# A change to a kernel

A Trainium2 kernel in Tile for eight cores. Each change is traced through the code before it is run; then its result is given, and at the end why.

## The inputs

From the reference program:

~~~python
kernel_name = 'mk_conv_preact_d2_conv_nchw256_d268d0'
~~~

The reference program's inputs, by name, type and shape, before any split over the cores:

~~~text
x: bfloat16 [32, 256, 32, 32]
L0_conv_weight: bfloat16 [256, 256, 3, 3]
L0_conv_bias: bfloat16 [256]
L1_conv_w1: bfloat16 [64, 256]
L1_conv_bn_gamma: bfloat16 [64]
L1_conv_bn_beta: bfloat16 [64]
L1_conv_bn_mean: bfloat16 [64]
L1_conv_bn_var: bfloat16 [64]
L1_conv_w2: bfloat16 [784, 64]
L1_conv_b2: bfloat16 [784]
~~~

## The kernel

This version passes the check below.

~~~python
import numpy as np
import concourse.bass as bass
from concourse import mybir
from concourse import replica_groups as RG
from concourse.dve_ops import TENSOR_ADD_SAT
from concourse.libnrt import PhysicalAddress
BF = mybir.dt.bfloat16
F16 = mybir.dt.float16
F32 = mybir.dt.float32
AF = mybir.ActivationFunctionType
ALU = mybir.AluOpType
NI = 4
HW = 1024
RB, CB = 11, 4
NW = RB * CB
PS = 24
Q = 126
FMAX = 65504.0
def input_shard_spec():
    return {"x": (("core_a", "core_b", "hbm"), None, None, None)}
def weave(*streams):
    steps = [(p, n, g) for n, (g, ps) in enumerate(st for st in streams if st) for p in ps]
    for _, _, g in sorted(steps, key=lambda e: (e[0], e[1])):
        next(g, None)
def kernel(tc, ins, outs):
    nc = tc.nc
    out = outs[0]
    x = ins["x"]
    gmat = np.zeros((128, 128), np.float32)
    for c in range(128):
        gmat[c, (c // 8) * 8:(c // 8) * 8 + 8] = 1.0 / 8.0
    par = (np.arange(128) // 16) % 2
    const = np.concatenate([gmat, (par == 0)[:, None], (par == 1)[:, None], np.eye(128)], axis=1).astype(np.float32)
    const_d = nc.inline_tensor(const)
    with tc.tile_pool(name="land", bufs=1, space=bass.MemoryType.DRAM) as dpool, \
            tc.sbuf_pool(name="persist", bufs=1) as pp, \
            tc.sbuf_pool(name="work", bufs=2) as wk, \
            tc.psum_pool(name="ps_cv", bufs=2) as ps_cv, \
            tc.psum_pool(name="ps_gen", bufs=4) as ps_gen, \
            tc.psum_pool(name="ps_c", bufs=1) as ps_c:
        land = [dpool.tile([8, 256, HW], BF, name=f"land{i}") for i in range(NI)]
        xt = [pp.tile([128, 2, HW], BF, name=f"x{i}") for i in range(NI)]
        with tc.collective(replica_groups=[list(range(8))], shared_outs=[l[:] for l in land], sems=2 * NI + 2) as cc:
            def xload(i):
                nc.scalar.dma_start(out=xt[i][:], in_=x[i].rearrange("(h c) y w -> c h (y w)", h=2))
            cst = pp.tile([128, 258], F32, name="cst")
            wpool_cm = tc.sbuf_pool(name="wload", bufs=1)
            wpool = wpool_cm.__enter__()
            wraw = [wpool.tile([128, 2304], BF, name=f"wraw{i}") for i in range(2)]
            wq = [wpool.tile([128, 2304], F16, name=f"wq{i}") for i in range(2)]
            wv = ins["L0_conv_weight"]
            for h in range(2):
                nc.sync.dma_start(out=xt[0][:, h, :], in_=x[0, 128 * h:128 * h + 128].rearrange("c y w -> c (y w)"))
            nc.scalar.dma_start(out=cst[:], in_=const_d[:])
            for oh in range(2):
                nc.sync.dma_start(out=wraw[oh][:], in_=wv[oh * 128:(oh + 1) * 128].rearrange("o c i j -> o (c i j)"))
            w1raw = pp.tile([128, 256], BF, name="w1raw")
            w2raw = pp.tile([98, 8, 128], BF, name="w2raw")
            b2raw = pp.tile([16, 49], BF, name="b2raw")
            cbb = pp.tile([128, 2], BF, name="cbb")
            bnb = pp.tile([128, 4], BF, name="bnb")
            ae = [pp.tile([128, 2, 34, 2, 17], F16, name=f"ae{i}") for i in range(2)]
            V = [pp.tile([128, 2, 4, 34, 16], F16, name=f"V{i}") for i in range(2)]
            zpad = [pp.tile([128, 2, CB, 39, 14], BF, name=f"zpad{i}") for i in range(2)]
            yt = [pp.tile([128, CB, 33, 8], BF, name=f"yt{i}") for i in range(2)]
            wp = pp.tile([128, 16, 168], BF, name="wp")
            bp = pp.tile([16, 168], BF, name="bp")
            xw = [pp.tile([128, 3, 4, CB, 128], BF, name=f"xw{k}") for k in range(2)]
            with nc.allow_non_contiguous_dma(reason="small parameter loads"):
                nc.sync.dma_start(out=cbb[:], in_=ins["L0_conv_bias"].rearrange("(h c) -> c h", h=2))
                for d in range(2):
                    nc.sync.dma_start(out=w2raw[:, :, 64 * d:64 * d + 64],
                                      in_=ins["L1_conv_w2"].rearrange("(t r) o -> r t o", r=98))
                    nc.sync.dma_start(out=w1raw[64 * d:64 * d + 64, :], in_=ins["L1_conv_w1"][:, :])
                for d in range(2):
                    for n, nm in enumerate(("bn_gamma", "bn_beta", "bn_mean", "bn_var")):
                        nc.sync.dma_start(out=bnb[64 * d:64 * d + 64, n:n + 1],
                                          in_=ins["L1_conv_" + nm].rearrange("(c o) -> c o", o=1))
                nc.sync.dma_start(out=b2raw[:], in_=ins["L1_conv_b2"].rearrange("(g k) -> g k", g=16))
            for k in range(2):
                for r in (0, 33):
                    nc.gpsimd.memset(ae[k][:, :, r], 0.0)
                nc.gpsimd.memset(ae[k][:, :, 1:33, 1, 0:1], 0.0)
                nc.gpsimd.memset(ae[k][:, :, 1:33, 0, 0:1], 0.0)
                nc.gpsimd.memset(ae[k][:, :, 1:33, :, 16:17], 0.0)
            nc.gpsimd.memset(wp[:], 0.0)
            nc.gpsimd.memset(bp[:], 0.0)
            for k in range(2):
                for h in range(2):
                    nc.gpsimd.memset(zpad[k][:, h, :, 0:3], 0.0)
                    nc.gpsimd.memset(zpad[k][:, h, :, 35:39], 0.0)
                    nc.gpsimd.memset(zpad[k][:, h, 0, 3:35, 0:3], 0.0)
                    nc.gpsimd.memset(zpad[k][:, h, 3, 3:35, 11:14], 0.0)
                nc.gpsimd.memset(yt[k][:, :, 32, :], 0.0)
                nc.gpsimd.memset(xw[k][64:128, 1, 3], 0.0)
            gm = cst[:, 0:128]
            m0, m1 = cst[:, 128:129], cst[:, 129:130]
            idf = cst[:, 130:258]
            warmw = pp.tile([128, 512], BF, name="warmw")
            nc.vector.memset(warmw[:], 0.0)
            eps = pp.tile([128, 2], F32, name="eps")
            nc.vector.memset(eps[:, 0:1], 1e-5)
            nc.vector.memset(eps[:, 1:2], 0.25e-5)
            warm = pp.tile([128, 1], F32, name="warm")
            nc.scalar.activation(warm[:], eps[:, 0:1], AF.Sqrt)
            ident = pp.tile([128, 128], BF, name="ident")
            nc.vector.tensor_copy(ident[:], idf)
            idq = {}
            for v in (0.5, 0.25, -0.25):
                idq[v] = pp.tile([128, 128], F16, name=f"idq{len(idq)}")
                nc.vector.tensor_scalar(idq[v][:], idf, v, None, ALU.mult)
            cbias = pp.tile([128, 2], F32, name="cbias")
            def stats(src, tag, var_scale, eps_col, sc):
                st = wk.tile([128, 2, 2, 6], F32, name="st" + tag)
                mv = wk.tile([128, 2, 2], F32, name="mv" + tag)
                for h in range(2):
                    for k in range(2):
                        nc.vector.bn_stats(st[:, h, k, :], src[:, h, 512 * k:512 * k + 512])
                    yield
                for h in range(2):
                    nc.vector.bn_aggr(mv[:, h, :], st[:, h, :, :])
                sq = wk.tile([128, 2], F32, name="sq" + tag)
                nc.vector.tensor_tensor(sq[:], mv[:, :, 0], mv[:, :, 0], ALU.mult)
                nc.vector.tensor_tensor(mv[:, :, 1], mv[:, :, 1], sq[:], ALU.add)
                yield
                ps = ps_gen.tile([128, 512], F32, name="gen")
                nc.tensor.matmul(ps[:, 0:4], gm, mv[:].rearrange("p h s -> p (h s)"), start=True, stop=True)
                yield
                gv = wk.tile([128, 2, 2], F32, name="gv" + tag)
                nc.vector.tensor_copy(gv[:].rearrange("p h s -> p (h s)"), ps[:, 0:4])
                nc.vector.tensor_tensor(sq[:], gv[:, :, 0], gv[:, :, 0], ALU.mult)
                nc.vector.tensor_tensor(sq[:], gv[:, :, 1], sq[:], ALU.subtract)
                nc.vector.tensor_scalar(sq[:], sq[:], 0.0, None, ALU.max)
                nc.scalar.activation(sq[:], sq[:], AF.Sqrt, bias=eps[:, eps_col:eps_col + 1], scale=var_scale)
                yield
                nc.vector.reciprocal(sc[:, :, 0], sq[:])
                nc.vector.scalar_tensor_tensor(sc[:, :, 1], gv[:, :, 0], -1.0, sc[:, :, 0], ALU.mult, ALU.mult)
                yield
            U = [pp.tile([128, 24, 128], F16, name=f"U{oh}") for oh in range(2)]
            TAPS = (((0, 0.5),), ((0, 0.25), (1, 0.25), (2, 0.25)), ((0, 0.25), (1, -0.25), (2, 0.25)), ((2, 0.5),))
            combos = [(k, ch, i) for k in range(4) for ch in range(2) for i in range(3)]
            def clip_steps(oh):
                for q in range(2):
                    sl = slice(1152 * q, 1152 * q + 1152)
                    nc.vector.tensor_scalar(wq[oh][:, sl], wraw[oh][:, sl], FMAX, -FMAX, ALU.min, ALU.max)
            def prep_conv_w(oh):
                wvw = wq[oh][:].rearrange("o (c t) -> o c t", t=9)
                for n0 in range(0, 24, 4):
                    ps = ps_gen.tile([128, 4, 128], F32, name="gen")
                    for u in range(4):
                        k, ch, i = combos[n0 + u]
                        for m, (j, v) in enumerate(TAPS[k]):
                            nc.tensor.matmul(ps[:, u, :], wvw[:, ch * 128:ch * 128 + 128, 3 * i + j], idq[v][:],
                                             start=(m == 0), stop=(m == len(TAPS[k]) - 1))
                    if (n0 // 4) % 2:
                        nc.vector.tensor_copy(U[oh][:, n0:n0 + 4, :], ps[:])
                    else:
                        nc.scalar.copy(U[oh][:, n0:n0 + 4, :], ps[:])
                    yield
            w1T = pp.tile([128, 2, 128], BF, name="w1T")
            bnsc = pp.tile([128, 2], F32, name="bnsc")
            ab = pp.tile([Q, 16, PS], BF, name="ab")
            def prep_involution():
                ps = ps_gen.tile([128, 4, 256], BF, name="gen")
                for h in range(2):
                    nc.tensor.transpose(ps[:, 0, h * 128:h * 128 + 128], w1raw[:, h * 128:h * 128 + 128], ident[:])
                nc.vector.tensor_copy(w1T[:].rearrange("p h o -> p (h o)"), ps[:, 0, :])
                yield
                ps = ps_gen.tile([128, 1024], BF, name="gen")
                for t in range(8):
                    nc.tensor.transpose(ps[:, 98 * t:98 * t + 98], w2raw[:, t, :], ident[0:98, 0:98])
                nc.vector.tensor_copy(wp[:].rearrange("p g (a b) -> p g a b", b=14)[:, :, 2:9, 7:14],
                                      ps[:, 0:784].rearrange("p (g i j) -> p g i j", g=16, i=7))
                nc.vector.tensor_copy(bp[:].rearrange("p (a b) -> p a b", b=14)[:, 2:9, 7:14],
                                      b2raw[:].rearrange("g (i j) -> g i j", i=7))
                yield
                ps = ps_gen.tile([128, 512], F32, name="gen")
                for r in range(3):
                    for s in range(8):
                        off = 14 * (2 - r) + 7 - s
                        nc.tensor.matmul(ps[0:Q, (r * 8 + s) * 16:(r * 8 + s) * 16 + 16],
                                         bp[:, off:off + Q], ident[0:16, 0:16], start=True, stop=True)
                nc.vector.tensor_copy(ab[:].rearrange("p g s -> p s g"), ps[0:Q, 0:384].rearrange("p (s g) -> p s g", g=16))
                bnf = pp.tile([128, 4], F32, name="bnf")
                nc.vector.tensor_copy(bnf[:], bnb[:])
                sd = pp.tile([128, 2], F32, name="sd")
                nc.scalar.activation(sd[:, 0:1], bnf[:, 3:4], AF.Sqrt, bias=eps[:, 0:1])
                nc.vector.reciprocal(sd[:, 1:2], sd[:, 0:1])
                nc.vector.tensor_tensor(bnsc[:, 0:1], bnf[:, 0:1], sd[:, 1:2], ALU.mult)
                nc.vector.tensor_tensor(sd[:, 0:1], bnf[:, 2:3], bnsc[:, 0:1], ALU.mult)
                nc.vector.tensor_tensor(bnsc[:, 1:2], bnf[:, 1:2], sd[:, 0:1], ALU.subtract)
                yield
            xbs = {}
            def pre_steps(i):
                X = xt[i]
                e = ae[i % 2]
                sc = wk.tile([128, 2, 2], F32, name="sca")
                yield from stats(X, "a", 0.25, 1, sc)
                for h in range(2):
                    xr = X[:, h, :].rearrange("p (y w e) -> p y w e", y=32, e=2)
                    for par_ in range(2):
                        o = e[:, h, 1:33, 1 - par_, par_:par_ + 16]
                        nc.scalar.activation(o, xr[:, :, :, par_], AF.Identity, bias=sc[:, h, 1:2], scale=sc[:, h, 0:1])
                yield
                E0, E1 = e[:, :, :, 0, 0:16], e[:, :, :, 0, 1:17]
                O0, O1 = e[:, :, :, 1, 0:16], e[:, :, :, 1, 1:17]
                for k, (a, b, op) in enumerate(((E0, E1, ALU.subtract), (O0, E1, ALU.add), (E1, O0, ALU.subtract), (O1, O0, ALU.subtract))):
                    eng = nc.vector if k < (3 if i == 0 else 2) else nc.gpsimd
                    eng.tensor_tensor(V[i % 2][:, :, k], a, b, op)
                yield
                xb = wk.tile([128, 2, HW], F32, name="xb")
                xbs[i] = xb
                for h in range(2):
                    nc.scalar.activation(xb[:, h, :], X[:, h, :], AF.Identity, bias=cbias[:, h:h + 1])
                yield
            def w16(a):
                return a.rearrange("p (a b) -> p a b", a=16)
            def conv_steps(i, oh):
                X = xt[i]
                v = V[i % 2]
                def finish(rh, bank, c1, t):
                    u = wk.tile([128, 256], F32, name="u")
                    q = wk.tile([128, 16, 16, 2], F16, name="q")
                    nc.vector.custom_op(TENSOR_ADD_SAT, out=q[:, :, :, 0], in0=w16(t[:]), in1=w16(bank[1][:, 0, :]), s0=FMAX, s1=-FMAX)
                    nc.vector.tensor_tensor(u[:], c1[:], bank[1][:, 0, :], ALU.subtract)
                    nc.vector.custom_op(TENSOR_ADD_SAT, out=q[:, :, :, 1], in0=w16(u[:]), in1=w16(bank[1][:, 1, :]), s0=FMAX, s1=-FMAX)
                    sl = slice(512 * rh, 512 * rh + 512)
                    nc.gpsimd.tensor_tensor(X[:, oh, sl], q[:].rearrange("p a b c -> p (a b c)"), xbs[i][:, oh, sl], ALU.add)
                todo = None
                for rh in range(2):
                    bank = [ps_cv.tile([128, 2, 256], F32, name="cv") for _ in range(2)]
                    for b in range(2):
                        for k in (2 * b, 2 * b + 1):
                            for n in range(6):
                                ch, ti = divmod(n, 3)
                                nc.tensor.matmul(bank[b][:, k % 2, :], U[oh][:, 6 * k + n, :],
                                                 v[:, ch, k, 16 * rh + ti:16 * rh + ti + 16, :],
                                                 start=(n == 0), stop=(n == 5))
                        if b == 0:
                            if todo:
                                finish(*todo)
                        else:
                            c1 = wk.tile([128, 256], F32, name="c1")
                            t = wk.tile([128, 256], F32, name="t")
                            nc.scalar.copy(c1[:], bank[0][:, 1, :])
                            nc.vector.tensor_tensor(t[:], bank[0][:, 0, :], c1[:], ALU.add)
                            todo = (rh, bank, c1, t)
                        yield
                finish(*todo)
                yield
            def mid_steps(i):
                X = xt[i]
                zp = zpad[i % 2]
                y = yt[i % 2]
                sc = wk.tile([128, 2, 2], F32, name="scb")
                yield from stats(X, "b", 1.0, 0, sc)
                for hh in range(2):
                    xr = X[:, hh, :].rearrange("p (y w) -> p y w", y=32)
                    for cb in range(CB):
                        lo, hi = max(0, 8 * cb - 3), min(32, 8 * cb + 11)
                        o = zp[:, hh, cb, 3:35, lo - 8 * cb + 3:hi - 8 * cb + 3]
                        eng = nc.gpsimd if (hh == 1 and i > 0) else nc.vector
                        eng.tensor_scalar(o, xr[:, :, lo:hi], sc[:, hh, 0:1], sc[:, hh, 1:2], ALU.mult, ALU.add)
                yield
                for rh in range(2):
                    ps = ps_gen.tile([128, 512], F32, name="gen")
                    for hh in range(2):
                        nc.tensor.matmul(ps[:], w1T[:, hh, :], zp[:, hh, :, 3 + 16 * rh:19 + 16 * rh, 3:11],
                                         start=(hh == 0), stop=(hh == 1))
                    nc.scalar.activation(y[:, :, 16 * rh:16 * rh + 16, :], ps[:].rearrange("p (c y w) -> p c y w", c=CB, y=16),
                                         AF.Relu, bias=bnsc[:, 1:2], scale=bnsc[:, 0:1])
                    yield
            def win_steps(i, h, xwt):
                zp = zpad[i % 2]
                for bp2 in range(2):
                    px = ps_gen.tile([128, 2, CB, 128], BF, name="gen")
                    for u in range(2):
                        blk = 2 * bp2 + u
                        for cb in range(CB):
                            nc.tensor.transpose(px[0:Q, u, cb, :], zp[:, h, cb, 9 * blk:9 * blk + 9, :].rearrange("p a b -> p (a b)"), ident[:])
                    yield
                    nc.vector.tensor_copy(xwt[0:Q, 0, 2 * bp2:2 * bp2 + 2], px[0:Q])
                    if bp2 == 0:
                        yield
                nc.sync.dma_start(out=xwt[0:84, 1, 0:4], in_=xwt[42:126, 0, 0:4])
                nc.sync.dma_start(out=xwt[84:126, 1, 0:3], in_=xwt[0:42, 0, 1:4])
                nc.sync.dma_start(out=xwt[0:42, 2, 0:3], in_=xwt[84:126, 0, 0:3])
                nc.sync.dma_start(out=xwt[42:126, 2, 0:3], in_=xwt[0:84, 0, 1:4])
                yield
            def gen_steps(i, h, A, split):
                y = yt[i % 2]
                yv = y[:].rearrange("o cb (rb r) s -> o r s rb cb", r=3)
                Af = A[:].rearrange("q g s w -> q (g s) w")
                chunks = [(k, min(11, 192 - k)) for k in range(0, 192, 11)]
                for c0 in range(0, len(chunks), 4):
                    quad = chunks[c0:c0 + 4]
                    tiles = [ps_gen.tile([128, 11, NW], F32, name="gen") for _ in quad]
                    for p0 in range(0, len(quad), 2):
                        for j in range(11):
                            for u in range(2):
                                k0, n = quad[p0 + u]
                                if j >= n:
                                    continue
                                g, s = divmod(k0 + j, PS)
                                r, s = divmod(s, 8)
                                lo = 64 * u
                                off = 14 * (2 - r) + 7 - s
                                nc.tensor.matmul(tiles[p0 + u][:, j, :], wp[lo:lo + 64, 8 * h + g, off:off + 128],
                                                 yv[lo:lo + 64, r, s, :, :], start=True, stop=True)
                    for u, (k0, n) in enumerate(quad):
                        if split and u in (1, 3) and c0 in (0, 8, 12):
                            nc.vector.tensor_copy(Af[:, k0:k0 + n, :], tiles[u][0:Q, 0:n, :])
                        else:
                            nc.scalar.copy(Af[:, k0:k0 + n, :], tiles[u][0:Q, 0:n, :])
                    yield
            def con_steps(i, h, A, xwt):
                X = xt[i]
                for r0 in range(0, RB, 4):
                    rbs = range(r0, min(r0 + 4, RB))
                    pc = ps_c.tile([128, 2, 2, 8, 32], F32, name="pc")
                    for rb in rbs:
                        b, rr = divmod(rb - r0, 2)
                        for cb in range(CB):
                            w = rb * CB + cb
                            ops = [(pc[32 * t:32 * t + 32, b, :, 3 * rr:3 * rr + 3, 8 * cb:8 * cb + 8],
                                    xwt[0:Q, rb % 3, rb // 3, cb, 32 * t:32 * t + 32]) for t in range(4)]
                            for t, (o, l) in enumerate(ops):
                                nc.tensor.matmul(o, l, ab[:, 8 * h + 2 * t:8 * h + 2 * t + 2, :], start=True, stop=False,
                                                 tile_position=(0, 32 * t))
                            for t, (o, l) in enumerate(ops):
                                nc.tensor.matmul(o, l, A[:, 2 * t:2 * t + 2, :, w], start=False, stop=True,
                                                 tile_position=(0, 32 * t))
                    yield
                    tt = wk.tile([128, 2, 192], F32, name="tt")
                    pv = [pc[:, :, g2, 0:6, :].rearrange("p b r c -> p b (r c)") for g2 in range(2)]
                    if r0 + 4 <= RB:
                        pieces = [(slice(0, 2), 192, 96 * r0)]
                    else:
                        pieces = [(slice(0, 1), 192, 96 * r0), (slice(1, 2), 64, 96 * r0 + 192)]
                    for bs, n, px0 in pieces:
                        nb = bs.stop - bs.start
                        xs = X[:, h, px0:px0 + nb * n].rearrange("p (b n) -> p b n", b=nb)
                        nc.vector.scalar_tensor_tensor(tt[:, bs, 0:n], pv[0][:, bs, 0:n], m0, xs, ALU.mult, ALU.add)
                        nc.vector.scalar_tensor_tensor(xs, pv[1][:, bs, 0:n], m1, tt[:, bs, 0:n], ALU.mult, ALU.add)
                    yield
            ov = out.rearrange("(r i) c y w -> i r c (y w)", i=NI)
            def exchange(sends, collects):
                def cut(t, piece):
                    _, c0, cn, p0, pn, _ = piece
                    return t[c0:c0 + cn, p0:p0 + pn]
                def mine(piece):
                    i, c0, cn, p0, pn, _ = piece
                    if cn == 256:
                        return xt[i][:, :, p0:p0 + pn]
                    return xt[i][:, c0 // 128, p0:p0 + pn]
                def split(t, piece):
                    return t.rearrange("(h p) x -> p h x", h=2) if piece[2] == 256 else t
                for arm in tc.SwitchCoreId([mybir.EngineType.Pool], n=128):
                    r = arm.logical % 8
                    base = arm.logical - r
                    phys = [RG.logical_to_physical_core_id(base + c, 0) for c in range(8)]
                    pa = PhysicalAddress.from_phys(phys[0], node_id=0)
                    if r != 0:
                        mask = RG.get_dma_mask_from_physical(arm.pa.phys, phys[0])
                        for pc in sends:
                            cc.remote_dma(split(cut(land[pc[0]][r], pc), pc), mine(pc), remote_sem=cc.sems[pc[5]],
                                          pid=pa.pnc, routing_id=pa.rid, dma_engine_mask=mask)
                    else:
                        cc.wait_entry_barrier(synchronizes=[l[:] for l in land])
                        tot = sum(bin(RG.get_dma_mask_from_physical(phys[c], phys[0])).count("1") for c in range(1, 8))
                        for pc in sends:
                            nc.gpsimd.dma_start(split(cut(ov[pc[0], 0], pc), pc), mine(pc))
                        for pc in collects:
                            i, c0, cn, p0, pn, sm = pc
                            cc.wait_inc(cc.sems[sm], tot, acquire=[land[i][:, c0:c0 + cn, p0:p0 + pn]])
                            nc.gpsimd.dma_start(ov[i, 1:8, c0:c0 + cn, p0:p0 + pn], land[i][1:8, c0:c0 + cn, p0:p0 + pn])
            pieces = [(n // 2, 128 * (n % 2), 128, 0, HW, n) for n in range(2 * NI - 1)]
            last = [(NI - 1, 128, 128, 384 * k, min(384, HW - 384 * k), 2 * NI - 1 + k) for k in range(3)]
            def move(n):
                exchange([pieces[n]], [pieces[n - 1]] if n else [])
                yield
            apool_box = []
            def drain(g):
                for _ in g:
                    pass
            def warm_pe(n):
                ps = ps_gen.tile([128, 512], F32, name="gen")
                for _ in range(n):
                    nc.tensor.matmul(ps[:], warmw[:, 0:128], warmw[:], start=True, stop=True)
            def body():
                warm_pe(9)
                pre0 = pre_steps(0)
                next(pre0)
                next(pre0)
                clip_steps(0)
                next(pre0)
                next(pre0)
                next(pre0)
                next(pre0)
                next(pre0)
                weave((prep_conv_w(0), (1, 2, 3, 4, 5, 6)), (pre0, (3.5,)))
                xload(1)
                clip_steps(1)
                nc.vector.tensor_copy(cbias[:], cbb[:])
                next(pre0)
                pre1 = pre_steps(1)
                weave((conv_steps(0, 0), (0, 2, 4, 6, 8)), (prep_conv_w(1), (1, 1.5, 3, 3.5, 5, 5.5)),
                      (pre1, (4.2, 5.2, 6.1, 6.2, 7.8, 7.9)))
                xload(2)
                wpool_cm.__exit__(None, None, None)
                apool_box.append(tc.sbuf_pool(name="abuf", bufs=3, reuse_waits="tile"))
                apool = apool_box[0].__enter__()
                weave((conv_steps(0, 1), (0, 2, 4, 6, 8)), (pre1, (1.2, 3.2, 5.2)), (prep_involution(), (2.4, 4.4, 6.4)))
                xload(3)
                weave((conv_steps(1, 0), (0, 2, 4, 6, 8)), (mid_steps(0), (1.1, 1.2, 2.1, 2.2, 4.2, 4.3, 4.9, 8.2, 8.3)))
                prev = None
                for s in range(2 * NI):
                    i, h = divmod(s, 2)
                    A = apool.tile([Q, 8, PS, NW], BF, name="A")
                    unit = s + 3
                    cv = conv_steps(*divmod(unit, 2)) if unit < 2 * NI else None
                    pre = pre_steps(unit // 2 + 1) if (unit % 2 == 1 and unit // 2 + 1 < NI) else None
                    mid = mid_steps(i + 1) if (h == 1 and i + 1 < NI) else None
                    weave((gen_steps(i, h, A, s >= 5), (0, 2, 4, 6, 8)),
                          cv and (cv, (0.5, 2.5, 4.5, 6.5, 8.5)),
                          prev and (con_steps(*prev), (0.8, 1.5, 2.8, 3.5, 4.8, 5.5)),
                          (win_steps(i, h, xw[h]), (0.7, 1.6, 2.6, 3.2)),
                          pre and (pre, (0.2, 1.2, 1.4, 2.55, 3.3, 3.9, 4.2, 5.2, 7)),
                          mid and (mid, (0.2, 1.2, 1.4, 2.55, 3.3, 3.9, 4.2, 7.1, 7.2)),
                          s and (move(s - 1), (6,)))
                    prev = (i, h, A, xw[h])
                con = con_steps(*prev)
                for k in range(3):
                    next(con)
                    next(con)
                    exchange([last[k]], [last[k - 1]] if k else pieces[-1:])
                exchange([], [last[-1]])
            with tc.manual_schedule():
                body()
            apool_box[0].__exit__(None, None, None)
~~~

## The check

Each version is built for the chip and then run in the instruction-level simulator with its race detector on. The run must end, and the outputs must be finite and agree with the reference within bounds. A version can fail by a data race, a semaphore race, a deadlock, NaN or inf, wrong values, a read of memory that it has not written, or a refusal by the build. The simulator fills memory that was never written with NaN and refuses most reads of bytes that still belong to an earlier tile. Tile gives a tile its slot at its first write; tiles of one tag take their slots in the order in which the code first writes them, while other ready work may be reordered; a deadlock over slots is found when the kernel is built.

## Change 1, to the kernel above

~~~diff
--- before.py
+++ after.py
@@ -201,7 +201,7 @@
                     for par_ in range(2):
                         o = e[:, h, 1:33, 1 - par_, par_:par_ + 16]
                         nc.scalar.activation(o, xr[:, :, :, par_], AF.Identity, bias=sc[:, h, 1:2], scale=sc[:, h, 0:1])
-                yield
+                        yield
                 E0, E1 = e[:, :, :, 0, 0:16], e[:, :, :, 0, 1:17]
                 O0, O1 = e[:, :, :, 1, 0:16], e[:, :, :, 1, 1:17]
                 for k, (a, b, op) in enumerate(((E0, E1, ALU.subtract), (O0, E1, ALU.add), (E1, O0, ALU.subtract), (O1, O0, ALU.subtract))):
@@ -211,8 +211,8 @@
                 xb = wk.tile([128, 2, HW], F32, name="xb")
                 xbs[i] = xb
                 for h in range(2):
-                    nc.scalar.activation(xb[:, h, :], X[:, h, :], AF.Identity, bias=cbias[:, h:h + 1])
-                yield
+                    nc.gpsimd.tensor_scalar(xb[:, h, :], X[:, h, :], cbias[:, h:h + 1], None, ALU.add)
+                    yield
             def w16(a):
                 return a.rearrange("p (a b) -> p a b", a=16)
             def conv_steps(i, oh):
@@ -398,19 +398,18 @@
                 next(pre0)
                 next(pre0)
                 next(pre0)
-                weave((prep_conv_w(0), (1, 2, 3, 4, 5, 6)), (pre0, (3.5,)))
+                weave((prep_conv_w(0), (1, 2, 3, 4, 5, 6)), (pre0, (1.5, 2.5, 3.5, 3.6)))
                 xload(1)
                 clip_steps(1)
                 nc.vector.tensor_copy(cbias[:], cbb[:])
-                next(pre0)
                 pre1 = pre_steps(1)
                 weave((conv_steps(0, 0), (0, 2, 4, 6, 8)), (prep_conv_w(1), (1, 1.5, 3, 3.5, 5, 5.5)),
-                      (pre1, (4.2, 5.2, 6.1, 6.2, 7.8, 7.9)))
+                      (pre0, (1.1, 1.2)), (pre1, (4.2, 5.2, 6.1, 6.2, 7.8, 7.9)))
                 xload(2)
                 wpool_cm.__exit__(None, None, None)
                 apool_box.append(tc.sbuf_pool(name="abuf", bufs=3, reuse_waits="tile"))
                 apool = apool_box[0].__enter__()
-                weave((conv_steps(0, 1), (0, 2, 4, 6, 8)), (pre1, (1.2, 3.2, 5.2)), (prep_involution(), (2.4, 4.4, 6.4)))
+                weave((conv_steps(0, 1), (0, 2, 4, 6, 8)), (pre1, (1.2, 2.2, 3.2, 4.2, 5.2, 5.4, 5.6)), (prep_involution(), (2.4, 4.4, 6.4)))
                 xload(3)
                 weave((conv_steps(1, 0), (0, 2, 4, 6, 8)), (mid_steps(0), (1.1, 1.2, 2.1, 2.2, 4.2, 4.3, 4.9, 8.2, 8.3)))
                 prev = None
@@ -425,7 +424,7 @@
                           cv and (cv, (0.5, 2.5, 4.5, 6.5, 8.5)),
                           prev and (con_steps(*prev), (0.8, 1.5, 2.8, 3.5, 4.8, 5.5)),
                           (win_steps(i, h, xw[h]), (0.7, 1.6, 2.6, 3.2)),
-                          pre and (pre, (0.2, 1.2, 1.4, 2.55, 3.3, 3.9, 4.2, 5.2, 7)),
+                          pre and (pre, (0.2, 1.2, 1.4, 2.55, 3.3, 3.9, 4.2, 4.55, 6.2, 6.3, 6.55, 6.6, 6.7)),
                           mid and (mid, (0.2, 1.2, 1.4, 2.55, 3.3, 3.9, 4.2, 7.1, 7.2)),
                           s and (move(s - 1), (6,)))
                     prev = (i, h, A, xw[h])
@@ -435,6 +434,6 @@
                     next(con)
                     exchange([last[k]], [last[k - 1]] if k else pieces[-1:])
                 exchange([], [last[-1]])
-            with tc.manual_schedule():
+            with tc.manual_schedule(engines={mybir.EngineType.PE,mybir.EngineType.DVE,mybir.EngineType.Pool,mybir.EngineType.SP}):
                 body()
             apool_box[0].__exit__(None, None, None)
~~~

### Trace

1. The hunks in order.
 - `pre_steps`, first hunk: the `yield` moves inside `for par_ in range(2)`, so four activations into `ae[i % 2]` become four segments instead of one.
 - `pre_steps`, second hunk: `xb` (tag `xb`, work pool, two slots) is filled by `nc.gpsimd.tensor_scalar` with `cbias` and `ALU.add` instead of an ACT Identity, with one yield per half.
 - `body`, first part: the weave of `prep_conv_w(0)` gives `pre0` four positions, one bare `next(pre0)` goes, and `pre0` gets (1.1, 1.2) in the next weave.
 - `body`, second part: `pre1` gets seven positions in the `conv_steps(0, 1)` weave.
 - Loop: `pre` gets thirteen positions instead of nine.
 - `tc.manual_schedule` gets an engine set of PE, DVE, Pool and SP. ACT is left out.

2. Segments of `pre_steps`. `stats` yields twice in its `bn_stats` loop, then after the `mv` add, the matmul, the Sqrt and the `scalar_tensor_tensor`: six. Then come four activation yields (7 to 10), one for V (11) and two for `xb` (12, 13). The total is 13, where it was 9.

3. Does `pre0` reach every segment before its consumers? Two nexts, `clip_steps(0)` and five nexts make seven, so segment 7 is the activation for h=0, par_=0. The weave at 1.5, 2.5, 3.5 and 3.6 runs segments 8, 9 and 10 (the other activations) and 11 (V[0]). `conv_steps(0, 0)` starts at position 0 of the next weave and reads `v[:, ch, k, ...]`, all four planes of which are written by then. This closes.

4. Is `cbias` read before it is written? `nc.vector.tensor_copy(cbias[:], cbb[:])` is traced before the weave that holds `pre0` at 1.1 and 1.2, and segments 12 and 13 are the first readers. The old bare `next(pre0)` stood after the copy as well. Running segment 12 one step earlier would have read unwritten bytes, but the first weave stops exactly at 11.

5. Is `xbs[0]` present when `finish` reads it? `conv_steps(0, 0)` runs rh=0,b=0 at 0, rh=0,b=1 at 2, and at 4 rh=1,b=0, which calls `finish(*todo)`. `xbs[0]` is set at 1.1 and both halves are written by 1.2. `finish` then writes `X[:, oh, sl]` in place. The `xb` reads of `X` come before that in the trace, and both are Pool instructions on the same partitions. The halves saved are therefore the untouched input.

6. `pre1`. The six positions 4.2 to 7.9 run segments 1 to 6. The seven positions 1.2, 2.2, 3.2, 4.2, 5.2, 5.4 and 5.6 run 7 to 13: activations to 4.2, V[1] at 5.2, `xb` at 5.4 and 5.6. The sum is 13. `conv_steps(1, 0)` begins in the following weave, so V[1] and `xbs[1]` are complete.

7. Loop trips. `pre` exists for s=0 (unit 3, image 2) and s=2 (unit 5, image 3). At s=4, unit 7, `unit // 2 + 1` is 4 and no generator is made. The thirteen positions match thirteen segments: stats to 3.9, activations at 4.2, 4.55, 6.2 and 6.3, V at 6.55, `xb` at 6.6 and 6.7. At s=0 the conv unit is (1,1), reading V[1] and `xbs[1]`, while image 2 writes V[0]. Unit 4 = (2,0) begins at s=1. At s=2 unit 5 is (2,1) on V[0], and image 3 writes V[1], whose last reader was unit 3 at s=0. No consumer is early.

8. Slots of `xb`. The first writes go 0, 1, 2, 3 over two slots. Image 2 takes the slot of image 0 at s=0, 6.6; the last reader of image 0 was `finish` in `conv_steps(0, 1)`, before the loop. Image 3 takes the slot of image 1 at s=2, whose last reader is unit 3 at s=0. No tile is first written ahead of the final use of the tile it displaces.

9. PSUM tag `gen`, four slots. The stats matmul (segment 4) stays at 2.55 and its readers at 3.3; `px` fills at 2.6 and drains at 3.2. The next quad of `gen_steps` starts at 4. The activation, V and `xb` segments take no PSUM. In the earlier weave `pre1`'s matmul stays at 6.2 and its readers at 7.8, with `prep_conv_w` finished at 5.5. The balance is as before.

10. Legality of the new Pool instruction. Input bf16 `X`, pointer scalar `cbias` F32 [128,1] and output F32 are all in SBUF, so the rule in the Trainium skill (PSUM page) that GpSimd has no PSUM access is met. The form `(out, in, scalar, None, op)` is used with `idq`, and Pool `tensor_scalar` with pointer scalars in `mid_steps`. The result is x plus bias in fp32, the same value as Identity with a bias. `finish` adds it from the same 128 partitions, so the warning in the Trainium skill's GPSIMD page about consecutive Pool instructions on different cores' partitions does not bite: each core reads only partitions it wrote itself.

11. Pool order with the exchange. At s=2 `move(1)` sits at 6 and `xb` follows at 6.6. On core 0, `cc.wait_inc` holds the Pool queue until the senders arrive. The senders' arms have no collect wait, and their data come from their own `xt`. The late `xb` delays core 0 only, so no cycle forms.

12. ACT outside the manual order: can its instructions run wrongly out of order? Its reads and writes (among them `U`, `ae`, `sq`, `c1`, `y`, `A`, `xload`) are all tracked, so the dependencies of the trace hold even when ready work is reordered. A later `xload` touches other `xt` tiles. The memsets of `ae` column 0 of plane 1 and column 16 of plane 0 overlap activation output, but they are traced before `body`, so the write-after-write is tracked.

13. Can a freed ACT meet a slot deadlock against the fixed queues? Among its first writes in the trace are `c1`, the first piece of each `A`, and `U`. Tiles of one tag keep code order. Each of PE, DVE, Pool and SP follows the trace, and step 8 and step 9 show that the trace order itself is executable, so the earliest unfinished instruction always has its inputs and its slot. `c1` has two slots and is read by the next `finish`. `A` has three slots and is read one trip later. No cycle is found.

14. Memory reuse of `wload` by `abuf`. The first `A` write is an ACT copy, no longer fixed in place. It needs `gen` matmuls that need `y`, from `mid_steps(0)`, which reads `X` after both convs of image 0. Conv (0,1) needs U[1], which needs every `prep_conv_w(1)` matmul reading `wq[1]`, and conv (0,0) needs U[0] and so `wq[0]`. The data chain thus orders the old readers before `A` even with ACT free.

15. Weighing. Segment counts match in all three places, producers precede consumers, and the Pool operands are legal. The riskiest new access is the Pool read of `cbias` at 1.1, closed by the copy traced just before that weave. What remains is the behaviour of the partial `engines` set, which the printed lines do not define; nothing in the dependencies breaks under it. The forecast is a pass.

Verdict before the run: it passes the check (chance of passing: 86 in 100).

### Result

The version passed the check.

## Why change 1 passed

A near version read memory that it had not written, or went out of bounds:

~~~text
concourse.bass_interp.WorkerFailure: Worker process crashed during simulation: 1 (exit code 1), 2 (exit code 1), 3 (exit code 1), 4 (exit code 1), 5 (exit code 1), 6 (exit code 1), 7 (exit code 1), 8 (exit code 1)
Worker 1 raised RuntimeError: Attempt to read data for sbuf tensor cbias_214 (id: 39) accessed memory that's uninitialized
(The other workers' errors are in this exception's `raised`, and on stderr.)
~~~

From that version to this one:

~~~diff
--- before.py
+++ after.py
@@ -399,5 +399,5 @@
                 next(pre0)
                 next(pre0)
-                weave((prep_conv_w(0), (1, 2, 3, 4, 5, 6)), (pre0, (1.5, 2.5, 3.5, 4.5, 4.6)))
+                weave((prep_conv_w(0), (1, 2, 3, 4, 5, 6)), (pre0, (1.5, 2.5, 3.5, 3.6)))
                 xload(1)
                 clip_steps(1)
~~~

The place most easily broken is the split of `pre0` around `nc.vector.tensor_copy(cbias[:], cbb[:])`. With the new yields `pre_steps` has 13 segments: six in `stats`, four activations, one for V, two for `xb`. Seven `next(pre0)` calls run segments 1 to 7, and the weave `(pre0, (1.5, 2.5, 3.5, 3.6))` runs 8 to 11, ending with V[0]. The `cbias` copy is traced next, and `(pre0, (1.1, 1.2))` then runs 12 and 13, the first readers of `cbias`.

The near version gave that first weave five positions, `(1.5, 2.5, 3.5, 4.5, 4.6)`. The fifth runs segment 12, `nc.gpsimd.tensor_scalar(xb[:, h, :], X[:, h, :], cbias[:, h:h + 1], None, ALU.add)`, for h=0, before the copy is traced. Dependencies follow trace order, so nothing made the read wait for the later write. The message names the tensor, `cbias_214`, as uninitialized; it does not name the reading instruction, but segment 12 is the only read moved ahead of the copy. The deciding rule comes from code and message: a tile's write must be traced before its first read.

The old code kept the order with a bare `next(pre0)` after the copy.

On a chip. No chip run of this version is shown, and a pass in the simulator leaves that open.

The trace in hindsight. The forecast was right. Step 4 decided it, and even named the near version's fault: "Running segment 12 one step earlier would have read unwritten bytes". Step 11 is false in "`cc.wait_inc` holds the Pool queue until the senders arrive": by default the call executes nothing and holds no engine; later accesses to the acquired buffers wait, here the DMA reading `land`. That DMA is issued by `nc.gpsimd`, and the Trainium skill's page on DMA says that a DMA's semaphore wait happens on the issuing sequencer, so the `xb` queued behind it on core 0 can still be late, as the step says. Its conclusion of no cycle stands. Steps 12 and 13 rest on the unprinted meaning of the `engines` set and on trace order being executable; the pass settles, for the simulator, that leaving ACT out builds and runs without a race or deadlock.

To carry over. When yields are added to a generator that is advanced by counted positions, recount its segments at each call site and check that no segment now runs before the trace of a write, such as the `cbias` copy, that it reads.
